# Two-layer block: sigmoid attention with channel gate, then truncated spectral mixing

A Trainium2 kernel in Tile, and a series of changes to it. Each change is traced through the code, then its result is given.

The kernel handles two pairs of images, each pair filling the 128 partitions of `xs[p]`. For every block of 512 queries, PE multiplies tiles of `kT` by the queries in `ask` into PSUM banks, ScalarE writes their sigmoids into `at`, and PE multiplies those by `vT` into an accumulator in bank 7 or bank 0. A planning loop first fixes the bursts, their banks and the steps placed in `together`, `alone` and `ends`; the loop under `tc.manual_schedule` then issues `energies(t + 1)` at the head of iteration t, followed by `attend`, `sigmoids(t + 1)`, the steps of `together` and last the steps of `ends`. Pair 0's key blocks below `DIRECT` come straight from `keys`; the other key blocks are stored by `values_of` in the DRAM tile `split` and brought back by `known_keys` through a `come` tile and a later copy. The second layer of pair 0 runs inside this loop and that of pair 1 after it, and semaphores and slot waits are derived from the order in which the code reads and writes each tile.

## The inputs

The reference program's inputs, by name, type and shape:

~~~text
x: float32 [4, 64, 96, 96]
L0_conv_wq: float32 [8, 64]
L0_conv_bq: float32 [8]
L0_conv_wk: float32 [8, 64]
L0_conv_bk: float32 [8]
L0_conv_wv: float32 [64, 64]
L0_conv_bv: float32 [64]
L0_conv_ca_w1: float32 [4, 64]
L0_conv_ca_w2: float32 [64, 4]
L1_conv_W_pos_re: float32 [64, 64, 16, 16]
L1_conv_W_pos_im: float32 [64, 64, 16, 16]
L1_conv_W_neg_re: float32 [64, 64, 16, 16]
L1_conv_W_neg_im: float32 [64, 64, 16, 16]
~~~

## The kernel

This version passes the check below. Parts that the changes do not touch are left out, as marked.

~~~python
from contextlib import ExitStack
import concourse.bass as bass
import concourse.tile as tile
from concourse import mybir
from concourse._compat import with_exitstack
F32 = mybir.dt.float32
F32R = mybir.dt.float32r
AF = mybir.ActivationFunctionType
ALU = mybir.AluOpType
AX = mybir.AxisListType
PSUM = bass.MemoryType.PSUM
P = 128
B, C, H, W = 4, 64, 96, 96
N = H * W
NPAIR = B // 2
C8 = C // 8
R = C // 16
KW = 16
KH = 32
NB = 512
NBLK = N // NB
NCH = N // P
TILES = 2 * NCH
SIZE, HEAD = 7, 4
DIRECT = 9
AHEAD = 6 * SIZE
ALL = NPAIR * NBLK * TILES
ENGINES = {mybir.EngineType.PE, mybir.EngineType.Activation, mybir.EngineType.DVE}
LAG = 8
SIDE = 4
U = KH * KW * 4
UPAD = 4 * SIDE
STRIP = 8 * W
SQ = 32
NSQ = H // SQ
NSTRIP = N // STRIP
ADDED = (6, 8, 10)
GN_EPS = 1e-5
QK = 4 * C8
FIRST = {"wq": P, "wk": P, "wv": P + QK, "pav": P, "bq": 1, "bk": 1, "low": 2, "nhalf": 1,
         "bv": P, "bqk": QK}
SECOND = {"w1": 2 * R, "w2": P, "ident": P, "fw": 2 * KW, "fh": 4 * KH, "gh": 2 * H, "gw": 4 * W}
PLACE, _at = {}, 0
for _name, _n in {**FIRST, **SECOND}.items():
    PLACE[_name] = slice(_at, _at + _n)
    _at += _n
NCONST = _at
NFIRST = sum(FIRST.values())
NSLOT = 6
NLATE = 3 * NSQ * P
@with_exitstack
def tile_kernel(ctx: ExitStack, tc: tile.TileContext, x, cst, late, spec, out):
    nc = tc.nc
    xf = x.rearrange("b c h w -> (b c) (h w)")
    outf = out.rearrange("b c h w -> (b c) (h w)")
    const = ctx.enter_context(tc.tile_pool(name="const", bufs=1))
    xpool = ctx.enter_context(tc.tile_pool(name="xpool", bufs=1))
    small = ctx.enter_context(tc.tile_pool(name="small", bufs=2))
    dram = ctx.enter_context(tc.tile_pool(name="dram", bufs=1, space=bass.MemoryType.DRAM))
    cs = const.tile([P, NCONST], F32, tag="cs", name="cs")
    xs = []
    for p in range(NPAIR):
        xt = xpool.tile([P, N], F32, tag=f"x{p}", name=f"x{p}")
        for s in range(9):
            cols = bass.ts(s, N // 9)
            queue = nc.scalar if p == 0 and s % 2 else nc.sync
            queue.dma_start(xt[:, cols], xf[bass.ts(p, P), cols])
        if p == 0:
# ... lines 69 to 71 left out
    vT = xpool.tile([P, NCH, P], F32, tag="vT", name="vT")
    def named(name, rows=P):
        return cs[:rows, PLACE[name]]
    pav, nhalf, low_sb, ident = named("pav"), named("nhalf"), named("low"), named("ident")
    turn = [0]
    def evacuate(dst, src):
        turn[0] ^= 1
        if turn[0]:
            nc.vector.tensor_copy(dst, src)
        else:
            nc.scalar.copy(dst, src)
    def group_stats(stats, bank, name):
        mv = small.tile([P, 2], F32, tag=f"mv_{name}", name=f"mv_{name}", bufs=1)
        mr = small.tile([P, 2], F32, tag=f"mr_{name}", name=f"mr_{name}")
        t = small.tile([P, 1], F32, tag="t", name=f"t_{name}")
        def first():
            nc.vector.bn_aggr(mv, stats.rearrange("p s k -> p (s k)"))
        def second():
            pm = bank(f"pm_{name}")
            nc.tensor.matmul(pm[:, 0:1], pav, mv[:, 0:1], start=True, stop=True)
            nc.vector.tensor_copy(mr[:, 0:1], pm[:, 0:1])
            d = small.tile([P, 1], F32, tag="d", name=f"d_{name}")
            nc.vector.tensor_tensor(d, mv[:, 0:1], mr[:, 0:1], ALU.subtract)
            nc.vector.scalar_tensor_tensor(t, d, d, mv[:, 1:2], ALU.mult, ALU.add)
        def third():
            pv = bank(f"pv_{name}")
            last = nc.tensor.matmul(pv[:, 0:1], pav, t, start=True, stop=True)
            ve = small.tile([P, 1], F32, tag="ve", name=f"ve_{name}")
            nc.vector.tensor_scalar(ve, pv[:, 0:1], GN_EPS, None, ALU.add)
            nc.gpsimd.tensor_tensor(mr[:, 1:2], ve, nhalf, ALU.pow)
            return last
        return mr, [first, second, third], mv
    def normalize(dst, src, mr):
        nc.vector.tensor_scalar(dst, src, mr[:, 0:1], mr[:, 1:2], ALU.subtract, ALU.mult)
    class Layer1:
        def __init__(self, p, gate, bank, move, queues):
            self.p, self.gate, self.bank, self.move, self.queues = p, gate, bank, move, queues
            self.vd = dram.tile([KH, 32, KW * C], F32, tag=f"vd{p}", name=f"vd_{p}")
            self.vt = None
        def combine(self, s, old):
            cols = bass.ts(s, STRIP)
            nc.vector.scalar_tensor_tensor(xs[self.p][:, cols], xs[self.p][:, cols], self.gate,
                                           old, ALU.mult, ALU.add)
        def spread(self, mr):
            p = self.p
            self.rs = small.tile([P, 3, 2], F32, tag="rs", name=f"rs_{p}")
# ... lines 118 to 124 left out
            m = small.tile([P, 2], F32, tag="m", name=f"m_{p}")
# ... lines 126 to 129 left out
        def constant_mode(self):
            for part in range(2):
                rows = bass.ts(part, C)
                at = self.ut[rows, 2 * part:2 * part + 2]
                nc.vector.tensor_tensor(at, at, self.rs[rows, 2, :], ALU.add)
        def mix(self, q, half):
# ... lines 136 to 148 left out
            if half == 0:
                return
            if q < KH // 4 - 1 and self.p == 1:
                self.queues[q % 2].dma_start(
                    self.vd[4 * q:4 * q + 4].rearrange("h s m -> (h s) m"), self.vms[q])
            else:
                for g in (0, 2, 3, 1):
                    stored = self.queues[min(g, 2)].dma_start(
                        self.vd[4 * q + g, :4 * SIDE], self.vms[q][32 * g:32 * g + 4 * SIDE, :])
            if self.p == 0 and q in (5, 7):
                self.back(q)
            elif q == 7:
# ... lines 161 to 176 left out
    class Hidden(Layer1):
        def __init__(self, p, gate, bank, move, work):
            super().__init__(p, gate, bank, move, (nc.sync,) * 3)
            self.work = work
            self.stats = small.tile([P, 2 * NSTRIP, 6], F32, tag="stats1", name=f"stats1_{p}")
            self.olds, self.xts, self.ah = {}, {}, None
            self.xd = dram.tile([NSTRIP, P, STRIP], F32, tag=f"xd{p}", name=f"xd_{p}")
            self.ad = dram.tile([H, 2 * KW, P], F32, tag=f"ad{p}", name=f"ad_{p}")
            self.zd = dram.tile([H, 2 * KW, 2, C], F32, tag=f"zd{p}", name=f"zd_{p}")
        def more_room(self):
            room = self.work.tile([P, 2 * KW * P], F32, tag="ah", name=f"room_{self.p}")
            rooms = [room[:, bass.ts(i, KW * C)] for i in range(4)]
            self.wts = (self.wts + rooms[:3]) * (KH // 8)
            self.place_of_vt = lambda: rooms[3]
        def fetch(self, s):
            p = self.p
            self.olds[s] = self.work.tile([P, STRIP], F32, tag="old", bufs=2, name=f"old_{p}_{s}")
            nc.sync.dma_start(self.olds[s], xf[bass.ts(p, P), bass.ts(s, STRIP)])
        def result(self, s, x1d):
            cols, old = bass.ts(s, STRIP), self.olds[s]
            if s + 1 < NSTRIP:
                self.fetch(s + 1)
            self.combine(s, old)
            nc.sync.dma_start(x1d[:, cols], xs[self.p][:, cols])
            nc.vector.transpose(old, xs[self.p][:, cols])
            nc.sync.dma_start(self.xd[s], old)
            for i in (2 * s, 2 * s + 1):
                nc.vector.bn_stats(self.stats[:, i, :], xs[self.p][:, bass.ts(i, STRIP // 2)])
        def turned(self, s):
            self.xts[s] = self.work.tile([W, STRIP // W * P], F32, tag="xT", bufs=2,
                                         name=f"xT_{self.p}_{s}")
            for n in range(NSQ):
                nc.sync.dma_start(
                    self.xts[s][bass.ts(n, SQ), :].rearrange("w (h k c) -> w h k c", k=4, c=SQ),
                    self.xd[s].rearrange("(k w) (h n c) -> n w h k c", k=4, n=NSQ, c=SQ)[n])
        def stats_steps(self):
            mr, steps, _ = group_stats(self.stats, self.bank, f"l1_{self.p}")
            return steps + [lambda: self.spread(mr)]
        def along_w(self, m):
            pa = self.bank(f"pa_{self.p}_{m}")
# ... lines 217 to 220 left out
            ae = self.work.tile([P, NB], F32, tag="ae", bufs=2, name=f"ae_{self.p}_{m}")
            self.move(ae, pa)
            if self.ah is None:
                self.ah = self.work.tile([P, 2 * KW * P], F32, tag="ah", name=f"ah_{self.p}")
# ... lines 225 to 231 left out
        def along_h(self, b):
# ... lines 233 to 245 left out
            t = self.work.tile([P, NB], F32, tag="ae", bufs=2, name=f"t_{self.p}_{b}")
# ... lines 247 to 254 left out
        def weights(self, rows):
            for h in rows:
                nc.sync.dma_start(self.wts[h], spec[h])
        def back_h(self, e, half, b):
# ... lines 259 to 263 left out
            zt = self.work.tile([P, NB], F32, tag="ae", bufs=2, name=f"zt_{self.p}_{b}_{first}")
# ... lines 265 to 272 left out
        def back_w(self, i, x1d):
            s = i // 2
            cols = bass.ts(s, STRIP)
            if i % 2 == 0:
                self.old = self.work.tile([P, STRIP], F32, tag="old", bufs=2,
# ... lines 278 to 285 left out
            if i % 2:
                nc.sync.dma_start(outf[bass.ts(self.p, P), cols], self.old)
    with tc.tile_pool(name="work", bufs=1) as work, \
            tc.tile_pool(name="kv", bufs=1) as kvp, \
            tc.tile_pool(name="q", bufs=2) as qp, \
            tc.tile_pool(name="att", bufs=1) as attp, \
            tc.tile_pool(name="ps_s", bufs=1, space=PSUM) as ps_s:
        banks = ps_s.tile([P, 8, NB], F32, tag="banks", name="banks")
        spare = [0]
        at = attp.tile([P, 14, NB], F32, tag="at", name="at")
        kT = kvp.tile([P, NBLK, 2, P], F32R, tag="kT", name="kT")
        split = [dram.tile([NBLK, QK, 3, NB], F32, tag=f"qk{p}", name=f"qk_{p}") for p in range(NPAIR)]
        def bank_a(name):
            return banks[:, spare[0], :]
        projected = [None]
        attended = [None]
        mark = [None]
        def low_or_high(dst, u, h, is_low):
            mark[0] = nc.vector.scalar_tensor_tensor(dst, h.bitcast(F32), is_low, u,
                                                     ALU.mult, ALU.add)
        def later(step):
            with tc.issue_after(mark[0].ins):
                step()
        def keys(p, s):
            pp = bank_a(f"pk_{p}_{s}")
            for e in range(2):
                cols = bass.ts(e, P // 2)
                projected[0] = nc.tensor.matmul(
                    pp[cols, :NB // 2], named("wk")[:, cols],
                    xs[p][:, bass.ts(2 * s + e, NB // 2)], start=True, stop=True)
            shape = [P, NB // 2]
            u = qp.tile(shape, F32, tag="turned", name=f"full_k_{p}_{s}")
            nc.vector.tensor_scalar(u.rearrange("p (h m) -> p m h", h=2),
                                    pp[:, :NB // 2].rearrange("p (m h) -> p m h", h=2),
                                    named("bk"), None, ALU.add)
            def rest():
                h = qp.tile(shape, F32R, tag="t", name=f"high_k_{p}_{s}", bufs=1)
                nc.vector.tensor_copy(h, u)
                low_or_high(kT[:, s, :, :].rearrange("p h m -> p (h m)"), u, h, low_sb[:, 1:2])
            return rest
        def values_of(p, s, width=P + QK):
            pp = banks[:, spare[0]:spare[0] + 2, :2 * width].rearrange(
                "p h (a m) -> p h a m", a=2)
            src = xs[p][:, bass.ts(s, NB)].rearrange("p (a m h) -> p a h m", a=2, h=2)
            for h in range(2):
                for a in range(2):
                    for e in range(2):
                        projected[0] = nc.tensor.matmul(
                            pp[bass.ts(e, P // 2), h, a, :], src[:, a, h, bass.ts(e, P // 2)],
                            named("wv")[:, :width], start=True, stop=True)
            def values():
                nc.vector.tensor_tensor(
                    vT[:, 4 * s:4 * s + 4, :].rearrange("p (h a) m -> p h a m", h=2),
                    pp[:, :, :, :P],
                    named("bv").unsqueeze(1).unsqueeze(1).to_broadcast([P, 2, 2, P]), ALU.add)
            if width == P:
                values()
                return None
            u = qp.tile([P, 2, 2, QK], F32, tag="u", name=f"u_{p}_{s}", bufs=1)
            nc.vector.tensor_tensor(
                u, pp[:, :, :, P:].rearrange("p h a m -> p a h m"),
                named("bqk").unsqueeze(1).unsqueeze(1).to_broadcast([P, 2, 2, QK]), ALU.add)
            values()
            def rest():
                t = qp.tile([P, 3, 2, 2, QK], F32R, tag="t", name=f"t_{p}_{s}", bufs=1)
                of = u.rearrange("p a h (b t o) -> p t b (a h) o", b=2, t=2)
                pieces = [(of[:, 1, b].unsqueeze(3).to_broadcast([P, 4, C8, 2]),
                           t[:, b].rearrange("p a h (l o y) -> p l (a h) o y", l=2, y=2))
                          for b in range(2)]
                pieces += [(of[:, 0].rearrange("p b k o -> p k b o"),
                            t[:, 2].rearrange("p a h (b o l) -> p l (a h) b o", b=2, l=2))]
                for whole, to in pieces:
                    nc.vector.tensor_copy(to[:, 0], whole)
                    nc.vector.tensor_tensor(to[:, 1], whole, to[:, 0].bitcast(F32), ALU.subtract)
                turned = qp.tile([P, 3, 2, NB // 8], F32, tag="turned", name=f"turned_{p}_{s}")
                nc.vector.transpose(turned.rearrange("p k a (m h) -> p (k a) h m", h=2),
                                    t.rearrange("p k a h m -> p (k a) h m").bitcast(F32))
                for g in range(4):
                    nc.sync.dma_start(
                        split[p][s].rearrange("r k (a g m) -> g r (k a) m", a=2, g=4)[g],
                        turned[bass.ts(g, QK)].rearrange("r k a m -> r (k a) m"))
            return rest
        def known_keys(p, s):
            come = work.tile([P, STRIP], F32, tag="old", bufs=2, name=f"come_{p}_{s}")[:, :NB // 2]
            for r in range(4):
                nc.gpsimd.dma_start(come[bass.ts(r, QK), :],
                                    split[p][s][:, r % 2, bass.ts(r // 2, NB // 2)])
            return lambda: nc.vector.tensor_copy(
                kT[:, s, :, :], come.rearrange("p (m h) -> p h m", h=2))
        def queries(p, n):
            q = qp.tile([P, NB], F32R, tag="q", name=f"q_{p}_{n}")
            for i in range(8):
                nc.sync.dma_start(
                    q[bass.ts(i, QK // 2), :].bitcast(F32),
                    split[p][n][bass.ts(i // 2 % 2, QK // 2), 2, :])
            return q
        def first_queries():
            pq = bank_a("pq_first")
            projected[0] = nc.tensor.matmul(pq, named("wq"), xs[0][:, :NB], start=True, stop=True)
            qu, qh = at[:, 12, :], at[:, 13, :].bitcast(F32R)
            nc.vector.tensor_scalar(qu, pq, named("bq"), None, ALU.add)
            nc.vector.tensor_copy(qh, qu)
            q = qp.tile([P, NB], F32R, tag="q", name="q_first")
            low_or_high(q, qu, qh, low_sb[:, 0:1])
            return q
        def energies(t):
            for i in range(total[t] - sizes[t], total[t]):
                r = 32 * (i % 4)
                nc.tensor.matmul(banks[:, bank_of(i), :],
                                 kT[r:r + 32, i % TILES // 8, i // 4 % 2, :],
                                 ask[i // TILES][r:r + 32, :], start=True, stop=True)
        def bank_of(i):
            return order[burst[i]][i - total[burst[i]] + sizes[burst[i]]]
        def parts(t):
            head = heads[t]
            for lo, part in ((0, order[t][:head]), (head, order[t][head:])):
                if part:
                    yield 7 * (t % 2) + lo, min(part), len(part)
        def place(i):
            of, bank, _ = next(p for p in parts(burst[i]) if p[1] <= bank_of(i) < p[1] + p[2])
            return of + bank_of(i) - bank
        def sigmoids(t):
            for of, bank, n in parts(t):
                nc.scalar.activation(at[:, of:of + n, :], banks[:, bank:bank + n, :], AF.Sigmoid)
        def values_times(t):
            h = done[t - 1] if t else 0
            while h < done[t]:
                n = 1 if h % 2 or h + 1 == done[t] else 2
                yield h // 2, slice(h % 2 * NB // 2, (h % 2 + n) * NB // 2)
                h += n
        def attend(items):
            for pair, cols in items:
                n, j = divmod(pair, NCH)
                acc = banks[:, 7 - n % 2 * 7, :]
                for b in range(2):
                    half = slice(b * C, (b + 1) * C)
                    attended[0] = nc.tensor.matmul(
                        acc[half, cols], vT[:, j, half], at[:, place(2 * pair + b), cols],
                        start=(j == 0), stop=(j == NCH - 1 and cols.stop == NB))
                if j == NCH - 1 and cols.stop == NB:
                    p, m = divmod(n, NBLK)
                    blk = xs[p][:, bass.ts(m, NB)]
                    nc.vector.scalar_tensor_tensor(blk, acc, 1.0, blk, ALU.mult, ALU.add,
                                                   accum_out=sums[p][:, m:m + 1])
                    mark[0] = nc.vector.tensor_reduce(maxs[p][:, m:m + 1], blk, AX.X, ALU.max)
        def stats_of(p):
            stats = small.tile([P, NBLK, 6], F32, tag="stats", name=f"stats0_{p}")
            mr, steps, mv = group_stats(stats, bank_a, f"l0_{p}")
            each = [lambda s=s: nc.vector.bn_stats(stats[:, s, :], xs[p][:, bass.ts(s, NB)])
                    for s in range(NBLK)]
            norm = [lambda s=s: normalize(xs[p][:, bass.ts(s, NB)], xs[p][:, bass.ts(s, NB)], mr)
                    for s in range(NBLK)]
            return each + steps, norm, mv
        sums = [small.tile([P, NBLK], F32, tag=f"sums{p}", name=f"sums_{p}") for p in range(2)]
        maxs = [small.tile([P, NBLK], F32, tag=f"maxs{p}", name=f"maxs_{p}") for p in range(2)]
        def after(p):
            f = small.tile([P, 2], F32, tag="f", name=f"f_{p}")
            hid = small.tile([2 * R, 2], F32, tag="hid", name=f"hid_{p}")
            gate = small.tile([P, 1], F32, tag="gate", name=f"gate_{p}")
            def means():
                tot = small.tile([P, 1], F32, tag="tot", name=f"tot_{p}")
                nc.vector.tensor_reduce(tot, sums[p], AX.X, ALU.add)
                nc.vector.tensor_scalar(f[:, 0:1], tot, 1.0 / N, None, ALU.mult)
                nc.vector.tensor_reduce(f[:, 1:2], maxs[p], AX.X, ALU.max)
            def hidden():
                ph = bank_a(f"ph_{p}")
                nc.tensor.matmul(ph[:2 * R, 0:2], named("w1"), f, start=True, stop=True)
                nc.vector.tensor_scalar(hid, ph[:2 * R, 0:2], 0.0, None, ALU.max)
            def gates():
                pg = bank_a(f"pg_{p}")
                projected[0] = nc.tensor.matmul(pg[:, 0:2], named("w2", 2 * R), hid,
                                                start=True, stop=True)
                gsum = small.tile([P, 1], F32, tag="gsum", name=f"gsum_{p}")
                nc.vector.tensor_reduce(gsum, pg[:, 0:2], AX.X, ALU.add)
                nc.scalar.activation(gate, gsum, AF.Sigmoid)
            return gate, [means, hidden, gates], f
        def warm(s, n=NB):
            return nc.tensor.matmul(banks[:, 7, :n], xs[0][:, s * NB:s * NB + P], xs[0][:, s * NB:s * NB + n],
                                    start=True, stop=True)
        each, norm0, _ = stats_of(0)
        for s, step in enumerate(each):
            last = step()
            if s < NBLK:
                warm(s, NB // 2)
        with tc.issue_after(last.ins):
            warm(NBLK - 3)
        def warm_behind():
            with tc.issue_after(projected[0].ins):
                warm(NBLK - 1, NB // 2)
        norm0[0]()
        norm0[1]()
        spare[0] = 2
        keys(0, 0)()
        warm_behind()
        spare[0] = 3
        q = first_queries()
        warm_behind()
        spare[0] = 0
        values_of(0, 0, P)
        warm_behind()
        together, alone, ends = {}, {}, {}
        def end(t, step):
            ends.setdefault(t, []).append(step)
        def arrive(t, p, s):
            come = []
            end(t, lambda: come.append(known_keys(p, s)))
            end(t + 2, lambda: come[0]())
        chain, ready, started = [], [0], [0]
        def follow(own, step, wait=1, since=0):
            chain.append((own, step, wait, since))
        early = []
        def fetch():
            held = xpool.tile([P, N], F32, tag="x0", name="w_early")
            early.extend(held[:, bass.ts(i, KW * C)] for i in range(9))
            for i, w in enumerate(early):
                nc.gpsimd.dma_start(w, spec[NSLOT + i])
        def second_layer(first):
            gate, steps, _ = after(0)
            end(first + 1, steps[0])
            for step in steps[1:]:
                follow(True, step, 2)
            l1 = Hidden(0, gate, bank_a, lambda dst, src: nc.vector.tensor_copy(dst, src), work)
            x1d = dram.tile([P, N], F32, tag="x1", name="x1d")
            end(first + 3, lambda: l1.fetch(0))
            for s in range(NSTRIP):
                end(first + 7 + 6 * s, lambda s=s: l1.result(s, x1d))
                end(first + 9 + 6 * s, lambda s=s: l1.turned(s))
            for m in range(H // 16):
                follow(True, lambda m=m: l1.along_w(m), 1, 22 + 12 * m)
            stats = l1.stats_steps()
            follow(None, stats[0])
            for step in stats[1:]:
                follow(True, step, 2)
            def workspace():
                ws = xpool.tile([P, N], F32, tag="x0", name="ws")
                l1.ut = ws[:, :U + UPAD]
                rows = [ws[:, U + UPAD + KW * C * i:U + UPAD + KW * C * (i + 1)]
                        for i in range(6)]
                l1.wts = rows[:5]
                l1.vms = [rows[5]] * (KH // 4)
                l1.z = ws[:, U + UPAD:U + UPAD + 3072].rearrange("q (h m) -> q h m", m=P)
                l1.weights(range(5))
            def more_room():
                l1.more_room()
                l1.weights(range(5, 8))
                l1.constant_mode()
            def mixing(q, half):
                l1.mix(q, half)
                if half and q + 2 < KH // 4:
                    l1.weights(range(4 * q + 8, 4 * q + 12))
            follow(None, workspace)
            for b in range(2):
                follow(True, lambda b=b: l1.along_h(b), 2)
            follow(None, more_room)
            for q in range(KH // 4):
                for half in range(2):
                    follow(True, lambda q=q, half=half: mixing(q, half), 2)
            for i in range(8):
                follow(True, lambda i=i: l1.back_h(i // 4, i // 2 % 2, i % 2), 2 if i else 7)
            for i in range(H // 4):
                follow(False, lambda i=i: l1.back_w(i, x1d), 2 if i else 9)
            follow(None, fetch, 30)
        each, norm1, mv1 = stats_of(1)
        again = vT.rearrange("p j m -> p (j m)")
        kept = [TILES * (NPAIR * NBLK - 1) + 2 * (STRIP // P) * (s + 1) for s in range(NSTRIP)]
        ask, asked, known, valued, normal, renewed, again_at = {0: q}, 1, 2, 2, 3, 0, 0
        heads = [HEAD]
        sizes, total, order, done, block, edges = [5], [5], [[4, 5, 6, 3, 2]], [], [], set()
        way = 1
        def bank_order(few, odd, n):
            if way < 0:
                odd = not odd
            if few:
                a = [4, 5, 6, 3, 2, 1]
            elif not odd:
                a = [4, 5, 6, 3, 2, 1, 0]
            elif 0 < n < HEAD:
                a = [5, 6, 7, 4, 3, 2, 1]
            else:
                a = [4, 5, 6, 7, 3, 2, 1]
            return a if way > 0 else [7 - bank for bank in a]
        while len(done) < len(sizes):
            t, was = len(done), done[-1] if done else 0
            n = max(1, -(-was // TILES))
            edge = TILES * n
            crossing = edge < min(ALL, total[t] - 1)
            block.append(n if crossing else n - 1)
            if crossing:
                edges.add(t)
                for i in range(4):
                    if n >= 10 and 4 * (n - 10) + i < NBLK:
                        end(t + 2 + i, norm1[4 * (n - 10) + i])
                    if 4 * (n - 1) + i <= NBLK:
                        end(t + 2 + i, each[4 * (n - 1) + i])
                if n in (6, 7):
                    alone[t + 3] = each[NBLK + n - 5]
                if n == NBLK:
                    second_layer(t)
                    ready[0] = started[0] = t
            elif total[t] < ALL:
                steps = together.setdefault(t, [])
                if known < DIRECT and known <= (total[t] + 2 * SIZE - 1) // 8:
                    steps.append((1, lambda s=known: keys(0, s)))
                    known += 1
                while (valued < min(NBLK, (total[t] + 5 * SIZE - 1) // 8 + 1)
                       and sum(n for n, _ in steps) <= 2):
                    steps.append((2, lambda s=valued: values_of(0, s)))
                    if valued >= DIRECT:
                        arrive(t, 0, valued)
                    valued += 1
                while normal < min(NBLK, valued + 2):
                    end(t, norm0[normal])
                    normal += 1
                if renewed < NBLK and was >= TILES * (NBLK - 1) + 8 * (renewed + 1):
                    steps.append((2, lambda s=renewed: values_of(1, s)))
                    arrive(t, 1, renewed)
                    renewed += 1
                if asked < NPAIR * NBLK and total[t] + AHEAD >= TILES * asked:
                    end(t, lambda n=asked: ask.update({n: queries(n // NBLK, n % NBLK)}))
                    asked += 1
                while chain and not steps and t not in alone:
                    own, step, wait, since = chain[0]
                    if t < max(ready[0] + wait, started[0] + since):
                        break
                    if own:
                        alone[t] = step
                    elif own is None:
                        end(t, step)
                    else:
                        steps.append((1, step))
                    ready[0] = t
                    chain.pop(0)
            if total[t] == ALL:
                done.append(ALL)
                break
            few = crossing or t in alone
            if together.get(t - 1):
                way = -way
            beside = sum(size for size, _ in together.get(t, ()))
            heads.append(HEAD - 1 if 0 < beside < HEAD else HEAD)
            order.append(bank_order(few, block[t] % 2, beside)[:ALL - total[t]])
            sizes.append(len(order[-1]))
            total.append(total[t] + sizes[-1])
            to = was + sizes[-1]
            if to > total[t] - to % 2:
                to = max(total[-1] - LAG, min(to, total[t] - total[t] % 2))
            done.append(max(edge + 2, to) if crossing else min(edge, to))
            while again_at < NSTRIP and done[t] >= kept[again_at]:
                end(t, lambda s=again_at: nc.sync.dma_start(
                    again[:, bass.ts(s, STRIP)], xf[bass.ts(1, P), bass.ts(s, STRIP)]))
                again_at += 1
        T = len(sizes)
        for s in range(again_at, NSTRIP):
            end(T - 1, lambda s=s: nc.sync.dma_start(
                again[:, bass.ts(s, STRIP)], xf[bass.ts(1, P), bass.ts(s, STRIP)]))
        burst = [t for t, size in enumerate(sizes) for _ in range(size)]
        assert not chain and renewed == NBLK and asked == NPAIR * NBLK
        energies(0)
        sigmoids(0)
        later(norm0[2])
        spare[0] = 7
        keys(0, 1)()
        spare[0] = 0
        values_of(0, 1)()
        with tc.manual_schedule(engines=ENGINES):
            put_off = []
            for t in range(T):
                if t + 1 < T:
                    energies(t + 1)
                if t in alone:
                    spare[0] = block[t] % 2 * 7
                    alone[t]()
                items = list(values_times(t))
                old = sum(1 for pair, _ in items if t and 2 * pair < total[t - 1])
                attend(items[:old])
                if t + 1 < T:
                    sigmoids(t + 1)
                at_work = next((i for i in range(old, len(items)) if sum(
                    c.stop - c.start for _, c in items[:i]) >= (heads[min(t + 1, T - 1)] + 1) * NB // 2), len(items))
                attend(items[old:at_work])
                i, put_by = 0, []
                for size, step in together.get(t, ()):
                    if size == 2 and i > 1:
                        put_by.pop(0)()
                    spare[0] = min(order[t + 1][i:i + size])
                    i += size
                    put_by += [step() or (lambda: None)]
                attend(items[at_work:])
                for step in put_by:
                    step()
                put_off += ends.get(t, [])
                if t + 1 not in edges:
                    for step in put_off:
                        step()
                    put_off = []
        spare[0] = 7
        gate, steps, f = after(1)
        with tc.issue_after(attended[0].ins):
            for n in (NB, NB // 2):
                nc.tensor.matmul(banks[:, 3, :n], cs[:, :P], cs[:, :n], start=True, stop=True)
        for step in steps:
            step()
    with tc.tile_pool(name="tail", bufs=1, reuse_waits="tile") as tail, \
            ExitStack() as banks:
        def psum(name, bufs=1):
            return banks.enter_context(
                tc.tile_pool(name=name, bufs=bufs, space=PSUM, reuse_waits="tile"))
        def place_of(tag, name):
            return tail.tile([P, KW * C], F32, tag=tag, name=name)
        def weight(tag, h):
            wts[h] = place_of(tag, f"w_{h}")
            nc.gpsimd.dma_start(wts[h], spec[h])
        wts = {NSLOT + i: w for i, w in enumerate(early)}
        for h in range(NSLOT - 4):
            weight(f"w{h}", h)
        lc = tail.tile([P, NLATE], F32, tag="late", name="lc")
# ... lines 702 to 704 left out
        w_mid = tail.tile([P, 4 * KW * C], F32, tag="z", name="w_mid")
# ... lines 706 to 708 left out
        def occupy(n, behind, pool):
            pd = pool.tile([P, NB], F32, tag="idle", name=f"idle_{behind.ins.name}")
            with tc.issue_after(behind.ins):
                for _ in range(n):
                    nc.tensor.matmul(pd, cs[:, :P], cs[:, :NB], start=True, stop=True)
        small_bank = psum("ps_m")
        l1 = Layer1(1, gate, lambda name: small_bank.tile([P, NB], F32, tag="m", name=name),
# ... lines 716 to 721 left out
        less = small.tile([P, 1], F32, tag="less", name="less")
        nc.vector.tensor_scalar(less, mv[:, 0:1], -1.0, None, ALU.mult)
        squares = small.tile([P, NSTRIP], F32, tag="squares", name="squares")
        pa_bank, pu_bank = psum("ps_w"), psum("ps_u")
        pu = [pu_bank.tile([P, NB], F32, tag=f"u{b}", name=f"pu_{b}") for b in range(2)]
# ... lines 727 to 731 left out
        for s in range(NSTRIP):
# ... lines 733 to 740 left out
            if i == 0:
                pa = pa_bank.tile([P, 2 * NB], F32, tag="a", name=f"pa_{n}", bufs=2)
# ... lines 743 to 752 left out
            nc.vector.transpose(a, pa.rearrange("q (h c) -> q c h", c=SQ))
            along_h.append(lambda part, n=n, v=a.rearrange("q (c s k) -> q s c k", s=2, k=KW): [
                nc.tensor.matmul(pu[b], fh[bass.ts(b, C), part, bass.ts(n, P)],
                                 v[bass.ts(b, C), part], start=(n == 0 and part == 0),
                                 stop=(n == NSQ - 1 and part == 1)) for b in range(2)])
            if n == 0:
                along_h[0](0)
# ... lines 760 to 762 left out
        var = small.tile([P, 1], F32, tag="var", name="var")
# ... lines 764 to 778 left out
        l1.ut = tail.tile([P, U + UPAD], F32, tag="u", name="u_1")
# ... lines 780 to 795 left out
        l1.vms = [tail.tile([P, KW * C], F32, tag="vm", bufs=4, name=f"vm_{q}")
# ... lines 797 to 799 left out
        l1.bank = lambda name: mix_bank.tile([P, NB], F32, tag="v", name=name, bufs=7)
        l1.place_of_vt = lambda: place_of("w0", "vt")
        for q in range(KH // 4):
            l1.mix(q, 0)
# ... lines 804 to 807 left out
        pz = [[pz_bank.tile([P, NB], F32, tag=f"z{b}{i}", name=f"pz_{b}_{i}") for i in range(4)]
# ... lines 809 to 817 left out
        z = tail.tile([P, P, SQ], F32, tag="z", name="z_1")
# ... lines 819 to 825 left out
        HG = 4
        rows_of = x1.rearrange("q (j g m) -> q g j m", j=NSQ, m=HG * W)
        for g in range(SQ // HG):
            py = py_bank.tile([P, NSQ, NB], F32, tag="y", name=f"py_{g}")
# ... lines 830 to 839 left out
def _constants(l0):
# ... lines 841 to 850 left out
    def put(name, what, rows=slice(0, P)):
        a[rows, PLACE[name]] = what
# ... lines 853 to 868 left out
    put("bv", np.tile(l0["bv"], 2)[None, :])
# ... lines 870 to 876 left out
    put("gh", np.tile(np.concatenate(gh, 1), (2, 1)))
# ... lines 878 to 880 left out
    for c, s in ((ch, sh), (sh, -ch)):
        for n in range(NSQ):
            rows = slice(n * SQ, (n + 1) * SQ)
            m = np.concatenate([np.kron(np.eye(2), c[rows]), np.kron(np.eye(2), s[rows])], 1)
            b.append(np.tile(m, (2, 1)))
    return a, np.concatenate(b, 1).astype(np.float32)
def kernel(**inputs):
# ... lines 888 to 890 left out
    given = {k: np.asarray(a) for k, a in inputs.items()}
    l0 = {k[len("L0_conv_"):]: a for k, a in given.items() if k.startswith("L0_conv_")}
    rows = [np.stack([given[f"L1_conv_W_{s}_re"], given[f"L1_conv_W_{s}_im"]])
            .transpose(3, 0, 1, 4, 2) for s in ("pos", "neg")]
# ... lines 895 to 903 left out
    for name, a in sent.items():
        arrays[f"in_{name}_dram"] = np.ascontiguousarray(a)
        args.append(nc.dram_tensor(f"in_{name}_dram", a.shape, mybir.dt.from_np(a.dtype),
                                   kind="ExternalInput").ap())
    args.append(nc.dram_tensor("out_0_dram", (B, C, H, W), F32, kind="ExternalOutput").ap())
# ... lines 909 to 913 left out
~~~

## The check

Each version is built for the chip and then run in the instruction-level simulator with its race detector on. The run must end, and the outputs must be finite and agree with the reference within bounds. A version can fail by a data race (a PSUM bank conflict among them), a semaphore race, a deadlock, NaN or inf, wrong values, a read of memory that it has not written, or a refusal by the build. The simulator fills memory that was never written with NaN and refuses most reads of bytes that still belong to an earlier tile. Tile gives a tile its slot at its first write; tiles of one tag take their slots in the order in which the code first writes them, while other ready work may be reordered; a deadlock over slots is found when the kernel is built.

## Change 1, to the kernel above

~~~diff
--- before.py
+++ after.py
@@ -22,7 +22,7 @@
 NCH = N // P
 TILES = 2 * NCH
 SIZE, HEAD = 7, 4
-DIRECT = 9
+DIRECT = 7
 AHEAD = 6 * SIZE
 ALL = NPAIR * NBLK * TILES
 ENGINES = {mybir.EngineType.PE, mybir.EngineType.Activation, mybir.EngineType.DVE}
@@ -315,6 +315,7 @@
                     xs[p][:, bass.ts(2 * s + e, NB // 2)], start=True, stop=True)
             shape = [P, NB // 2]
             u = qp.tile(shape, F32, tag="turned", name=f"full_k_{p}_{s}")
+            h = qp.tile(shape, F32R, tag="t", name=f"high_k_{p}_{s}", bufs=1)
             nc.vector.tensor_scalar(u.rearrange("p (h m) -> p m h", h=2),
                                     pp[:, :NB // 2].rearrange("p (m h) -> p m h", h=2),
                                     named("bk"), None, ALU.add)
~~~

The change lowers `DIRECT` from 9 to 7 and adds in `keys` an outer `tile()` call for `h`, beside the one in `rest`. Two things are to be checked: whether `known_keys` fills `kT` blocks 7 and 8 before the `energies` bursts that read them, and whether the outer `h` leaves the one slot of tag `"t"` free for the tiles that are written.

Up to the first crossing `total[t]` is 5 + 7t, so burst k holds items 7k - 2 to 7k + 4. Blocks 7 and 8 begin at items 56 and 64, in bursts 8 and 9, whose `energies` open iterations 7 and 8. The `valued` loop admits s while 8s is within `total[t] + 34` and the step sizes sum to at most 2: block 7 enters at t = 4 and block 8 at t = 5, each beside a `keys` step. `arrive` loads `come` at the end of that iteration, after `rest` has stored `split`, and copies at the ends of iterations 6 and 7. Both copies stand directly ahead of the reading burst. The smallest member of `edges` is 21, so neither copy is put off. At the end of iteration 6 the `come` of block 10 finds both `"old"` slots taken and waits for block 8's copy, which ends iteration 7 and needs nothing of block 10.

Nothing writes or reads the outer `h`, and a tile takes its slot at its first write, so it takes none. `rest` binds a local `h`, which `tensor_copy` writes and `low_or_high` reads. The next writer of tag `"t"` comes later in DVE order and waits for that read.

Verdict: it passes the check.

Result: the version passed the check.

## Change 2, on top of change 1

~~~diff
--- before.py
+++ after.py
@@ -315,7 +315,6 @@
                     xs[p][:, bass.ts(2 * s + e, NB // 2)], start=True, stop=True)
             shape = [P, NB // 2]
             u = qp.tile(shape, F32, tag="turned", name=f"full_k_{p}_{s}")
-            h = qp.tile(shape, F32R, tag="t", name=f"high_k_{p}_{s}", bufs=1)
             nc.vector.tensor_scalar(u.rearrange("p (h m) -> p m h", h=2),
                                     pp[:, :NB // 2].rearrange("p (m h) -> p m h", h=2),
                                     named("bk"), None, ALU.add)
@@ -490,7 +489,7 @@
         def arrive(t, p, s):
             come = []
             end(t, lambda: come.append(known_keys(p, s)))
-            end(t + 2, lambda: come[0]())
+            end(t + 3, lambda: come[0]())
         chain, ready, started = [], [0], [0]
         def follow(own, step, wait=1, since=0):
             chain.append((own, step, wait, since))
@@ -588,7 +587,7 @@
                 if known < DIRECT and known <= (total[t] + 2 * SIZE - 1) // 8:
                     steps.append((1, lambda s=known: keys(0, s)))
                     known += 1
-                while (valued < min(NBLK, (total[t] + 5 * SIZE - 1) // 8 + 1)
+                while (valued < min(NBLK, (total[t] + 4 * SIZE - 1) // 8 + 1)
                        and sum(n for n, _ in steps) <= 2):
                     steps.append((2, lambda s=valued: values_of(0, s)))
                     if valued >= DIRECT:
~~~

The change drops the outer `h` from `keys`, runs the copy in `arrive` at `t + 3`, and schedules `values_of(0, s)` with a lead of `4 * SIZE`. Two things are to be checked: whether each copy into `kT[:, s, :, :]` precedes the first `energies` burst reading it, and whether the two slots of tag `"old"` suffice for the `come` tiles outstanding at once.

`DIRECT` is 7, so `keys` never fills block 7. The `valued` loop admits s while 8s is within `total[t] + 27`, with `total[t]` equal to 5 + 7t: block 7 needs 56, and the bound is 53 at t = 3 and 60 at t = 4. Its load runs at the end of iteration 4 and its copy at the end of iteration 7. Burst 8 holds items 54 to 60, and `energies(8)` is the first call of iteration 7. Items 54 and 55 read block 6, which `keys` wrote in iteration 5; item 56 reads `kT[0:32, 7, 0, :]`. The copy is issued after that matmul and is ordered behind it, so the matmul takes bytes that nothing has written.

At the end of iteration 6 the `come` tiles of blocks 7 and 8 hold both `"old"` slots, and that of block 9 must wait. It waits for block 7's copy, which waits for the DMAs of its own tile, issued two iterations sooner, and for earlier work, none of which needs block 9's tile. That wait closes no circle, so the early read is what is met.

Verdict: it reads memory that it has not written, or goes out of bounds.

Result: the version read memory that it had not written, or went out of bounds.

~~~text
RuntimeError: Attempt to read data for sbuf tensor kT_107 (id: 11) accessed memory that's uninitialized
~~~

## Change 3, to the kernel above

~~~diff
--- before.py
+++ after.py
@@ -587,11 +587,11 @@
                 if known < DIRECT and known <= (total[t] + 2 * SIZE - 1) // 8:
                     steps.append((1, lambda s=known: keys(0, s)))
                     known += 1
-                while (valued < min(NBLK, (total[t] + 5 * SIZE - 1) // 8 + 1)
+                while (valued < min(NBLK, (total[t] + 4 * SIZE - 1) // 8 + 1)
                        and sum(n for n, _ in steps) <= 2):
                     steps.append((2, lambda s=valued: values_of(0, s)))
                     if valued >= DIRECT:
-                        arrive(t, 0, valued)
+                        end(t, lambda s=valued: known_keys(0, s))
                     valued += 1
                 while normal < min(NBLK, valued + 2):
                     end(t, norm0[normal])
~~~

The change schedules `values_of(0, s)` with a lead of `4 * SIZE` and replaces `arrive` for pair 0 with a single `end` entry calling `known_keys(0, s)`. Two things are to be checked: whether every `kT[:, s, :, :]` from `DIRECT` on is written before `energies` reads it for pair 0, and whether `vT` is filled before `attend` reads each block.

`known_keys(0, s)` issues four DMAs into `come` and returns a lambda holding the `tensor_copy` into `kT[:, s, :, :]`. The new `end` entry calls `known_keys`, but the loop `for step in put_off:` ignores what a step returns, so the lambda is never called. With `DIRECT` at 9, `keys` fills blocks 0 to 8 and nothing fills 9 to 17 for pair 0; `arrive(t, 1, renewed)` begins only in pair 0's last query block. `total[t]` is 5 + 7t, so burst 10 holds items 68 to 74. `energies(10)`, at the head of iteration 9, reaches item 72 and reads `kT[0:32, 9, 0, :]`, which is unwritten. A chip would multiply leftover bytes.

`values()` writes `vT` inside its step. Under the bound `total[t] + 27`, `values_of(0, 9)` runs in iteration 6, and `attend` first needs that block in iteration 10. The closest cases in the loop, blocks 2 and 3, are written in iterations 0 and 1 and needed in iterations 2 and 3. `vT` is filled in time, so the missing key copy decides.

Verdict: it reads memory that it has not written, or goes out of bounds.

Result: the version read memory that it had not written, or went out of bounds.

~~~text
RuntimeError: Attempt to read data for sbuf tensor kT_107 (id: 11) accessed memory that's uninitialized
~~~

## Change 4, on top of change 1

This one passes the check and is taken as given; later changes start from it.

~~~diff
--- before.py
+++ after.py
@@ -315,7 +315,6 @@
                     xs[p][:, bass.ts(2 * s + e, NB // 2)], start=True, stop=True)
             shape = [P, NB // 2]
             u = qp.tile(shape, F32, tag="turned", name=f"full_k_{p}_{s}")
-            h = qp.tile(shape, F32R, tag="t", name=f"high_k_{p}_{s}", bufs=1)
             nc.vector.tensor_scalar(u.rearrange("p (h m) -> p m h", h=2),
                                     pp[:, :NB // 2].rearrange("p (m h) -> p m h", h=2),
                                     named("bk"), None, ALU.add)
~~~

## Change 5, on top of change 4

~~~diff
--- before.py
+++ after.py
@@ -587,7 +587,7 @@
                 if known < DIRECT and known <= (total[t] + 2 * SIZE - 1) // 8:
                     steps.append((1, lambda s=known: keys(0, s)))
                     known += 1
-                while (valued < min(NBLK, (total[t] + 5 * SIZE - 1) // 8 + 1)
+                while (valued < min(NBLK, (total[t] + 4 * SIZE - 1) // 8 + 1)
                        and sum(n for n, _ in steps) <= 2):
                     steps.append((2, lambda s=valued: values_of(0, s)))
                     if valued >= DIRECT:
~~~

The change shortens the lead at which `values_of(0, s)` is scheduled from `5 * SIZE` to `4 * SIZE`. Two things are to be checked: whether the copy that `arrive` places at `t + 2` writes `kT[:, s, :, :]` before the first `energies` burst reading that block, and whether `values_of(0, s)` fills its part of `vT` before `attend` reads it.

`total[t]` is 5 + 7t, and the loop admits s while 8s is within `total[t] + 27`. Blocks 7 to 11 enter at t = 4 to 8; at t = 9 the bound is 95 against 96, so blocks 12 to 17 enter at t = 10 to 15. Their copies end iterations 6 to 10 and 12 to 17. Burst k holds items 7k - 2 to 7k + 4, which puts the first items, 8s, in bursts 8 to 12 and 14 to 19; those `energies` open iterations 7 to 11 and 13 to 18. Every copy ends the iteration directly before its first reader, and none is put off, since the smallest member of `edges` is 21.

`done[t]` is 7t + 4, so `attend` in iteration t covers items 7t - 3 to 7t + 3. `values()` writes `vT` within its step. Block 2 is written in iteration 0 and needed in 2, block 7 in 4 and needed in 8, block 17 in 15 and needed in 19. From block 4 on, the lead is three iterations or more.

Verdict: it passes the check.

Result: the version passed the check.
